# A change to a kernel

A Trainium2 kernel in raw Bass. Each change is traced through the code before it is run; then its result is given, and at the end why.

## The inputs

From the reference program:

~~~python
kernel_name = 'mk_xattn_ffn_d4_seqx_r8_a664a6'
~~~

The reference program's inputs, by name, type and shape:

~~~text
x: float32 [8, 128, 128]
ctx_1024: float32 [8, 128, 128]
mask_Bx1xSxS2_bk0: bool [8, 1, 128, 128]
L0_xattn_Wq: float32 [128, 128]
L0_xattn_Wk: float32 [128, 128]
L0_xattn_Wv: float32 [128, 128]
L0_xattn_Wo: float32 [128, 128]
L0_ffn_Ws: float32 [128, 8]
L0_ffn_bs: float32 [8]
L0_ffn_W1: float32 [8, 128, 512]
L0_ffn_b1: float32 [8, 512]
L0_ffn_W2: float32 [8, 512, 128]
L0_ffn_b2: float32 [8, 128]
L1_xattn_W_q: float32 [128, 128]
L1_xattn_W_k: float32 [128, 128]
L1_xattn_W_v: float32 [128, 128]
L1_xattn_W_proj: float32 [128, 128]
L1_xattn_b_proj: float32 [128]
L1_ffn_w_gate: float32 [384, 128]
L1_ffn_w_up: float32 [384, 128]
L1_ffn_w_down: float32 [128, 384]
L2_xattn_Wq: float32 [128, 128]
L2_xattn_bq: float32 [128]
L2_xattn_Wkv: float32 [128, 256]
L2_xattn_bkv: float32 [256]
L2_xattn_Wo: float32 [128, 128]
L2_xattn_bo: float32 [128]
L2_ffn_centroids: float32 [8, 128]
L2_ffn_ln_g: float32 [8, 128]
L2_ffn_ln_b: float32 [8, 128]
L2_ffn_W1: float32 [8, 128, 512]
L2_ffn_b1: float32 [8, 512]
L2_ffn_W2: float32 [8, 512, 128]
L2_ffn_b2: float32 [8, 128]
L3_xattn_Wq: float32 [16, 128, 8]
L3_xattn_bq: float32 [16, 8]
L3_xattn_Wk: float32 [16, 128, 8]
L3_xattn_bk: float32 [16, 8]
L3_xattn_Wv: float32 [16, 128, 8]
L3_xattn_bv: float32 [16, 8]
L3_xattn_Wo: float32 [128, 128]
L3_xattn_bo: float32 [128]
L3_ffn_routers: float32 [4, 128, 16]
L3_ffn_W1: float32 [16, 128, 512]
L3_ffn_W2: float32 [16, 512, 128]
~~~

## The kernel

This version passes the check below. Parts that the changes do not touch are left out, as marked.

~~~python
import concourse.bass as bass
from concourse import mybir
from contextlib import ExitStack
F32 = mybir.dt.float32
BF16 = mybir.dt.bfloat16
I32 = mybir.dt.int32
U32 = mybir.dt.uint32
U8 = mybir.dt.uint8
ALU = mybir.AluOpType
ACT = mybir.ActivationFunctionType
AX = mybir.AxisListType
P = 128
B = 8
# ... lines 14 to 22 left out
E8, E16 = 8, 16
# ... lines 24 to 31 left out
NT = 4
# ... lines 33 to 55 left out
        self.before, self.par = before, par
# ... lines 57 to 59 left out
    def all_stored(self, p):
        return 16 * (self.par[p] + (self.nb + 1 - p) // 2)
M0 = Mix(0, "gelu", E8, B, 0, (0, 0), 1, 0, 0, None)
M1 = Mix(2, "relu", E8, NG8, B, None, 5, 1, 1, 0)
MC = [Mix(3, "silu", E16, NG, B + NG8 + NG * i, None, 7 + i, 2 + i, 1 + i, 1 + i) for i in range(NT)]
TIE = -(2.0 ** -25)
def build(nc, a, out):
    ctx = ExitStack()
    with ctx:
        def sb(name, shape, dt=F32):
            return ctx.enter_context(nc.sbuf_tensor(name, shape, dt))
        sems = {}
        def S(name):
            if name not in sems:
                sems[name] = ctx.enter_context(nc.semaphore(name))
            return sems[name]
        def due(n):
            return not (isinstance(n, int) and n <= 0)
        x = sb("x", [P, B, D])
        xn = sb("xn", [P, B, D])
        xnT = sb("xnT", [P, B * P])
        ctxT = sb("ctxT", [P, B * P])
        KT = sb("KT", [P, 2, B, P])
        Va = sb("Va", [P, B, H, DH + 1])
        Qa = sb("Qa", [P, 2, P])
        Mp = sb("Mp", [P, H, ROWS])
        rs = sb("rs", [P, H])
        o_sb = sb("o_sb", [P, D])
        oT = sb("oT", [P, P])
        scr = sb("scr", [P, 3 * QC * B * P])
        PT = [scr[:, 0:2048].rearrange("p (c n) -> p c n", c=2), scr[:, 6144:8192].rearrange("p (c n) -> p c n", c=2)]
        QT = scr[:, 2048:4096].rearrange("p (c b q) -> p c b q", c=2, b=B)
        Km = scr[:, 4096:6144].rearrange("p (u c v k) -> p u c v k", u=2, c=2, v=HV)
        hot = scr[:, 4096:8192].bitcast(BF16).rearrange("p (e b s) -> p e b s", e=E8, b=B)
        probs = scr[:, 4096:5120].rearrange("p (b e k) -> p b e k", b=B, e=E8)
        prob1 = probs[:, :, :, 0]
        same = scr[:, 9152:9216].bitcast(BF16)
        above = scr[:, 8192:8704].bitcast(BF16)
        tv = scr[:, 8704:8704 + E8 * B * 5 // 2].bitcast(BF16).rearrange("p (e b n) -> p e b n", e=E8, b=B)
        prest = scr[:, 8896:8896 + B * E8].rearrange("p (e b) -> p e b", e=E8)
        ties = scr[:, 8960:8960 + 3 * B * E8].rearrange("p (n b e) -> p n b e", n=3, b=B)
# ... lines 101 to 106 stand in the diff
        wv = sb("wv", [P, 4, D])
        wo = sb("wo", [P, 4, D])
        bcol = sb("bcol", [P, 8, 2])
        bv = sb("bv", [P, 2, D])
        bo = sb("bo", [P, 3, D])
        ident = sb("ident", [P, P])
        identb = sb("identb", [P, P], BF16)
        tri = sb("tri", [P, P], BF16)
        ones = sb("ones", [P, P])
        onesb = sb("onesb", [P, P], BF16)
        hmask = sb("hmask", [P, HC])
        hmask4 = sb("hmask4", [P, HV])
        ind = sb("ind", [P, 2, 2, HC * P], BF16)
        half = sb("half", [P, B])
        spare = sb("spare", [P, 1])
        stats = sb("stats", [P, B, 6])
        mv = sb("mv", [P, B, 2])
        rstd = sb("rstd", [P, B])
        big = sb("big", [P, 4 * E8 * F])
        wraw = big[:, 2 * E8 * F:2 * E8 * F + 1280].rearrange("p (n d) -> p n d", n=10)
        wqr = big[:, 2 * E8 * F + 1280:2 * E8 * F + 2432].rearrange("p (n k) -> p n k", n=3)
        W1 = {0: big[:, 0:E8 * F], 2: big[:, 2 * E8 * F:3 * E8 * F], 3: big[:, 0:E16 * F]}
        W2 = {0: big[:, E8 * F:2 * E8 * F], 2: big[:, 3 * E8 * F:4 * E8 * F], 3: big[:, E16 * F:2 * E16 * F]}
        b1r = sb("b1r", [P, E8, F])
        b2r = sb("b2r", [P, E8, D])
        nb1 = sb("nb1", [P, FC + 1, E8])
        nbd = sb("nbd", [P, GS, FC + 1, 2])
        b28 = sb("b28", [E8, D])
        b2p = sb("b2p", [E8, D])
        lnT = sb("lnT", [P, 2, E8])
        b8 = sb("b8", [E8, F])
        e8w = sb("e8w", [E8, 3, D])
        rw = sb("rw", [P, 2, E8])
        rw16 = sb("rw16", [P, NT, E16])
        bs8 = sb("bs8", [P, E8])
        lg = sb("lg", [P, B * E16])
        lt = sb("lt", [P, B * E16])
        ohb = sb("ohb", [P, B * E16], BF16)
        r1 = sb("r1", [P, B])
        wtop = sb("wtop", [P, B])
        erev = sb("erev", [P, E16])
# ... lines 148 to 220 left out
        psum = ctx.enter_context(nc.psum_tensor("psum", [P, 8, 512], F32))
        bank = [psum[:, n, :] for n in range(8)]
# ... lines 223 to 322 left out
        def dve_attention(dve, link, L):
# ... lines 324 to 349 left out
                if L in OB:
                    link(dve, ins)
                    ins = dve.tensor_tensor(xi, xi, bo[:, OB[L], :], ALU.add)
                ins.then_inc(S("x_res"), 1)
            n = XL[L] + 1
            if L < 3:
                dve_values(dve, L)
            for i in range(-1, B + 2):
                ahead = i + 1 < B
                if 0 <= i < B:
                    shifted_queries(i)
                if ahead:
                    if L == 0:
                        zeros(i + 1, 0)
                    else:
                        maxima(i + 1, 0)
                if i > 2:
                    dve.wait_ge(S("x_res"), n0 + i - 2)
                    last = tile_stats(dve, [i - 3], x)
                if i == B:
                    part_variance(dve, link, n, 0, last)
                if i == B + 1:
                    normalise_tiles(dve, n, 0, x, xn, range(0, 4))
                if i > 1:
                    normalise(i - 2)
                if L == 0 and i == B - 1:
                    dve.wait_ge(S("ld_mask"), 16)
                    dve.tensor_scalar(fill[:, :, :], mask8[:, :, :], 1.0, -FILL, ALU.subtract, ALU.mult
                                      ).then_inc(S("fill_ready"), 1)
                if i == B + 1:
                    normalise_tiles(dve, n, 0, x, xn, range(4, 6))
                if ahead:
                    if L == 0:
                        maxima(i + 1, 0)
                        zeros(i + 1, 1)
                    if i < 0 or L > 0:
                        maxima(i + 1, 1)
                if i > 1:
                    residual(i - 2)
                if ahead and L == 0 and i >= 0:
                    maxima(i + 1, 1)
# ... lines 391 to 398 stand in the diff
                    ins.then_inc(S("xnT_ps"), 1)
        def pe_attention(pe, L):
            n0 = B * L
            if L == 1:
                pe.wait_ge(S("ld_wv"), 64)
                pe.wait_ge(S("fill_ready"), 1)
                pe.wait_ge(S("w_pad"), len(PAD))
                pe.wait_ge(S("wt_copied"), 1)
            if L == 2:
                pe.wait_ge(S("b2_folded"), 1)
            if L == 3:
                pe.wait_ge(S("y_ready"), M0.nb + M1.nb)
                pe.wait_ge(S("hT_copied"), M0.nb + M1.nb)
            def project(w, src, n):
                h, c = n // 2, n % 2
                return pe.matmul(bank[4 + n], w[:, L, HC * c:HC * c + HC, :].rearrange("p h r -> p (h r)"),
                                 src[:, 512 * h:512 * h + 512], start=True, stop=True)
            def scores(i, c):
                pe.wait_ge(S(f"km_ready{c}"), n0 + i + 1)
                if i > 1:
                    pe.wait_ge(S(f"exp{c}"), n0 + i - 1)
                if i == 1 and c == 1:
                    pe.wait_ge(S("max1"), n0 + 1)
                u = scores_unit(i, c)
                for r in range(2):
                    ins = pe.matmul(bank[u + r], QT[64 * r:64 * r + 64, c, i, :],
                                    Km[64 * r:64 * r + 64, i % 2, c, :, :].rearrange("p v k -> p (v k)"),
                                    start=True, stop=L > 1, skip_group_check=L < 2)
                if L == 1:
                    for r in range(2):
                        ins = pe.matmul(bank[u + r].rearrange("p (j k) -> p j k", j=4), identb[:, :],
                                        fill[:, i, :].unsqueeze(1).to_broadcast([P, 4, P]),
                                        start=False, stop=True, skip_group_check=True)
                ins.then_inc(S(f"scores{c}"), 1)
            def mask_zeros(i, c):
                pe.wait_ge(S(f"zeros{c}"), i + 1)
                u = scores_unit(i, c)
                for r in range(2):
                    ins = pe.matmul(bank[u + r], identb[:, :], ind[:, i % 2, c, 512 * r:512 * r + 512],
                                    start=False, stop=True, skip_group_check=True)
                ins.then_inc(S(f"masked{c}"), 1)
# ... lines 440 to 447 left out
            def weights(i, c):
# ... lines 449 to 457 left out
                for v in range(HV):
                    for r in range(2):
                        rows = slice(64 * r, 64 * r + 64)
                        ins = pe.matmul(bank[u + r][:, P * v:P * v + P], Km[rows, i % 2, c, v, :], Qa[rows, c, :],
                                        start=v == 0, stop=L > 1, skip_group_check=True)
                for r in range(2):
                    if L == 0:
                        for j in range(HV):
                            k = P * (HV * r + j)
                            ins = pe.matmul(bank[u + r][:, P * j:P * j + P], ind[:, i % 2, c, k:k + P], identb[:, :],
                                            start=False, stop=True, skip_group_check=True)
                    if L == 1:
                        ins = pe.matmul(bank[u + r].rearrange("p (j k) -> p j k", j=4), fill[:, i, :],
                                        identb[:, :].unsqueeze(1).to_broadcast([P, 4, P]),
                                        start=False, stop=True, skip_group_check=True)
# ... lines 473 to 500 left out
                for b in HALVES[n]:
                    pe.wait_ge(S("xn_ready"), XR[L] + b + 1)
                    ins = pe.transpose(bank[6 * n][:, P * (b % 4):P * (b % 4) + P], xn[:, b, :], ident[:, :])
                ins.then_inc(S("xnT_ps"), 1)
            def queries(n):
                pe.wait_ge(S("xnT_copied"), 2 * XT[L] + n // 2 + 1)
                pe.wait_ge(S("k_copied"), 4 * L + n + 1)
                project(wq, xnT, n).then_inc(S("q_ps"), 1)
            for n in range(2):
                project(wk, ctxT, n).then_inc(S("k_ps"), 1)
            for b in range(B):
                ins = pe.matmul(bank[2 + b // 4][:, P * (b % 4):P * (b % 4) + P], ctxT[:, P * b:P * b + P],
                                wv[:, L, :], start=True, stop=True)
                if b % 4 == 3:
                    ins.then_inc(S("v_ps"), 1)
            if L == 1:
                pe.wait_ge(S("x_combined"), 2)
            for n in range(2, 4):
                project(wk, ctxT, n).then_inc(S("k_ps"), 1)
            turn(0)
            queries(0)
            queries(1)
            pe.wait_ge(S("k_copied"), 4 * L + 3)
            turn(1)
            pe.wait_ge(S("q_copied"), 4 * L + 1)
            scores(0, 0)
            queries(2)
            pe.wait_ge(S("q_copied"), 4 * L + 2)
            pe.wait_ge(S("v_copied"), L + 1)
            scores(0, 1)
            queries(3)
            pe.wait_ge(S("q_copied"), 4 * L + 4)
            if L == 0:
                pe.wait_ge(S("consts"), 1)
                for c in range(2):
                    mask_zeros(0, c)
            for i in range(B + 2):
                here, ahead = i < B, i + 1 < B
                if here:
                    turn_maxima(i)
                if ahead:
# ... lines 542 to 547 stand in the diff
                    if L == 0:
                        mask_zeros(i + 1, 0)
                    scores(i + 1, 1)
                if 0 < i <= B:
                    attend(i - 1, 0)
                if i > 1:
# ... lines 554 to 561 stand in the diff
                    weights(i, 1)
        def steps(eng, nb, first, last, step):
            turns = (nb - 3) // 4
            for j in range(first, 2):
                step(j, j % 2, lambda d, j=j: 0 <= j + d < nb)
            with eng.Fori(0, turns) as t:
                for p in range(4):
                    step(2 + 4 * t + p, p % 2, lambda d: True)
            for j in range(2 + 4 * turns, last):
                step(j, j % 2, lambda d, j=j: 0 <= j + d < nb)
        def expert(eng, m, j):
            return j
        def pe_blocks(pe, m):
            n0 = m.before
            w1, w2 = W1[m.layer], W2[m.layer]
            def tokens(j, p):
                pe.wait_ge(S(f"gathered{p}"), m.stored(j, p) + 16)
                if due(n0 + j):
                    pe.wait_ge(S("xsT_copied"), n0 + j)
                pe.transpose(bank[0][:, 0:P], xs[:, p, :], ident[:, :]).then_inc(S("xsT_ps"), 1)
            def hidden(j, p):
                e = expert(pe, m, j)
                pe.wait_ge(S("xsT_copied"), n0 + j + 1)
                pe.matmul(bank[1], xsT[:, p, :], w1[:, bass.ds(e * F, F)], start=True, stop=True
                          ).then_inc(S("h_ps"), 1)
            def transposes(j):
                pe.wait_ge(S("h_ready"), n0 + j + 1)
                if due(n0 + j):
                    pe.wait_ge(S("hT_copied"), n0 + j)
                for c in range(FC):
                    ins = pe.transpose(bank[2][:, P * c:P * c + P], hs[:, P * c:P * c + P], ident[:, :])
                ins.then_inc(S("hT_ps"), 1)
            def combine(j, p):
                pe.wait_ge(S("y_ready"), n0 + j + 1)
                for b in range(B):
                    ins = pe.matmul(bank[6 + b // 4][:, P * (b % 4):P * (b % 4) + P], oh[:, p, P * b:P * b + P],
                                    ys[:, p, :], start=False, stop=True, skip_group_check=True)
                ins.then_inc(S("combined"), 1)
            def outputs(j, p):
                e = expert(pe, m, j)
                pe.wait_ge(S("hT_copied"), n0 + j + 1)
# ... lines 603 to 669 left out
        def pe_logits(pe, k, router, E, tiles=range(B)):
            for b in tiles:
                if b % 4 == 0:
                    pe.wait_ge(S("xnT_copied"), 2 * k.xt + b // 4 + 1)
                ins = pe.matmul(bank[4][:, E * b:E * b + E], xnT[:, P * b:P * b + P], router, start=True, stop=True)
            if b == B - 1:
                ins.then_inc(S("logits"), 1)
        def pe_counts(pe, k, E):
            pe.wait_ge(S("onehot"), k.route + 1)
            pe_prefix(pe, E).then_inc(S("counts"), 1)
        def pe_prefix(pe, E):
            pe.matmul(bank[5][:, 0:B * E], tri[:, :], ohb[:, 0:B * E], start=True, stop=False)
            for b in range(B - 1):
                n = B - 1 - b
                pe.matmul(bank[5][:, E * b + E:B * E].rearrange("p (b e) -> p b e", b=n), onesb[:, :],
                          ohb[:, E * b:E * b + E].unsqueeze(1).to_broadcast([P, n, E]),
                          start=False, stop=b == B - 2)
            for b in range(B):
                ins = pe.matmul(bank[5][:, 256:256 + E], onesb[:, :], ohb[:, E * b:E * b + E],
                                start=b == 0, stop=b == B - 1)
            return ins
        def dve_softmax(dve, link, k, E, bias=None):
            v = lambda t: t[:, 0:B * E].rearrange("p (b e) -> p b e", b=B)
            dve.wait_ge(S("logits"), k.logits + 1)
            if bias is None:
                link(dve, dve.tensor_copy(lg[:, 0:B * E], bank[4][:, 0:B * E]))
            else:
                link(dve, dve.tensor_tensor(v(lg), v(bank[4]), bias.unsqueeze(1).to_broadcast([P, B, E]), ALU.add))
            link(dve, dve.tensor_reduce(r1[:, :].unsqueeze(2), v(lg), AX.X, ALU.max))
            dve.tensor_tensor(v(lg), v(lg), r1[:, :].unsqueeze(2).to_broadcast([P, B, E]), ALU.subtract
                              ).then_inc(S("logits_shifted"), 1)
            dve.wait_ge(S("logits_exp"), k.exps + 1)
            link(dve, dve.tensor_reduce(r1[:, :].unsqueeze(2), v(lt), AX.X, ALU.add))
            link(dve, dve.reciprocal(r1[:, :], r1[:, :]))
            r1w = r1[:, :].unsqueeze(2).to_broadcast([P, B, E]).unsqueeze(3).to_broadcast([P, B, E, ROWS])
            return dve.tensor_tensor(probs, v(lt).unsqueeze(3).to_broadcast([P, B, E, ROWS]), r1w, ALU.mult)
        def act_softmax(act, k, E):
            act.wait_ge(S("logits_shifted"), k.exps + 1)
            act.activation(lt[:, 0:B * E], lg[:, 0:B * E], ACT.Exp).then_inc(S("logits_exp"), 1)
            if E == E16:
# ... lines 710 to 715 stand in the diff
            for b in range(B):
                ins = pe.transpose(bank[6 + b // 4][:, P * (b % 4):P * (b % 4) + P],
                                   probs[:, b, :, :].rearrange("p e k -> p (e k)"), ident[:, :])
            ins.then_inc(S("probsT"), 1)
            pe.wait_ge(S("tokens_numbered"), 2)
            for r in range(len(BITS)):
                pe.wait_ge(S("enough"), r + 1)
                pe.matmul(bank[4][:, 64 + r:65 + r], same[:, :], enough[:, :], start=True, stop=True
                          ).then_inc(S("digit_ps"), 1)
            pe.wait_ge(S("pick_step"), 1)
            pe.transpose(bank[4][:, P:2 * P], low.bitcast(F32).to_broadcast([P, P]), ident[:, :]
                         ).then_inc(S("pick_ps"), 1)
            pe.wait_ge(S("wq4T"), 3)
            pe.wait_ge(S("e8w_copied"), 1)
            pe.wait_ge(S("wt_copied"), 1)
            pe.wait_ge(S("pick_step"), 2)
            pe_prefix(pe, E16).then_inc(S("pick_ps"), 1)
            pe.wait_ge(S("tokens_numbered"), 3)
            for e in range(E8):
                pe.wait_ge(S("pick_step"), e + 3)
                if e > 1:
                    pe.wait_ge(S("indices"), e - 1)
                for b in range(B):
# ... lines 739 to 744 stand in the diff
            dve_softmax(dve, link, M0, E8, bs8[:, :]).then_inc(S("probs"), 1)
            for r, bit in enumerate(BITS):
                dve.tensor_scalar(kv[:, r:r + 1], iotp[:, :], ROWS - 1 if r + 1 < len(BITS) else 3, bit,
                                  ALU.bitwise_and, ALU.logical_shift_left)
            link(dve, dve.memset(low, 0))
            rows = psum[:, 6:8, :].rearrange("p a n -> p (a n)")
            dve.wait_ge(S("probsT"), 1)
            for r, bit in enumerate(BITS):
                step = 2.0 ** bit
                last = r + 1 == len(BITS)
                limit = kv[:, 0:1] if r == 0 else cand
                link(dve, dve.tensor_scalar(above, rows, limit.bitcast(F32), None, ALU.is_ge, ALU.add,
                                            accum_out=cnt[:, :]))
                dve.tensor_scalar(enough[:, :], cnt[:, :], CAP - 0.5, 0.25 if last else step, ALU.is_ge, ALU.mult
                                  ).then_inc(S("enough"), 1)
                if not last:
                    link(dve, dve.tensor_tensor(base, low, kv[:, r + 1:r + 2], ALU.bitwise_or))
                dve.wait_ge(S("digit_ps"), r + 1)
                link(dve, dve.tensor_scalar(delta, bank[4][:, 64 + r:65 + r], -step, None, ALU.add))
                if not last:
                    link(dve, dve.tensor_tensor(cand, base, delta, ALU.bitwise_or))
                ins = dve.tensor_tensor(low, low, delta, ALU.bitwise_or)
                if last:
                    ins.then_inc(S("pick_step"), 1)
                else:
                    link(dve, ins)
            dve.memset(psum[:, 6:8, :], 0.0).then_inc(S("sums_clear"), 1)
            over = ohb[:, :].rearrange("p (b g e) -> p b g e", b=B, g=2)
            dve.wait_ge(S("pick_ps"), 1)
            limits = bank[4][:, P:2 * P].rearrange("p (e k) -> p e k", e=E8)[:, :, 0].unsqueeze(1).to_broadcast([P, B, E8])
            dve.tensor_tensor(over[:, :, 0, :], prob1, limits, ALU.is_gt)
            dve.tensor_tensor(over[:, :, 1, :], prob1, limits, ALU.is_equal).then_inc(S("pick_step"), 1)
            dve.wait_ge(S("pick_ps"), 2)
            ahead = bank[5][:, 0:P].rearrange("p (b g e) -> p b g e", b=B, g=2)
            link(dve, dve.tensor_scalar(c1[:, 0:E8], bank[5][:, 256:256 + E8], -1.0, float(CAP), ALU.mult, ALU.add))
            need = c1[:, 0:E8].unsqueeze(1).to_broadcast([P, B, E8])
            dve.tensor_tensor(ties[:, 0], ahead[:, :, 1, :], need, ALU.min)
            link(dve, dve.tensor_tensor(ties[:, 1], ahead[:, :, 1, :], need, ALU.is_lt))
            dve.tensor_tensor(ties[:, 1], ties[:, 1], over[:, :, 1, :], ALU.mult)
            link(dve, dve.scalar_tensor_tensor(ties[:, 0], ties[:, 0], 2.0 * P, ahead[:, :, 0, :], ALU.add, ALU.add))
# ... lines 785 to 994 left out
            act.wait_ge(S("act_step"), QC + 2)
            act.activation(QV[:, 2, :], QV[:, 2, :], ACT.Identity, bias=unmagic).then_inc(S("act_scaled"), 1)
            act.wait_ge(S("b2_folded_ps"), 1)
            act.activation(b2p[:, :], bank[6][0:E8, P:P + D], ACT.Copy).then_inc(S("b2_folded"), 1)
        def pool_quantised(pool):
            pool.memset(hT[:, :], 0.0).then_inc(S("b1z_clear"), 1)
            for c in range(1, QC):
                pool.wait_ge(S("gate_taken" if c == 1 else "gate2_taken"), 2 if c == 1 else 1)
                pool.tensor_scalar(QG[:, c, :], QG[:, c, :], MAGIC, None, ALU.subtract).then_inc(S("gate_whole"), 1)
            for c in range(QC):
                pool.wait_ge(S("up_taken"), c + 1)
                pool.tensor_scalar(QU[:, c, :], QU[:, c, :], MAGIC, None, ALU.subtract).then_inc(S("up_whole"), 1)
        def pe_quantised(pe):
            def fold_b1(experts):
                p = lambda c, e: bank[6][:, E8 * c + e:E8 * c + e + 1]
                for c in range(FC if experts[0] == 0 else 0):
                    pe.matmul(bank[6][:, E8 * c:E8 * c + E8], b8[:, P * c:P * c + P], ident[0:E8, 0:E8],
                              start=c == 0, stop=False, skip_group_check=True)
                for e in experts:
                    for c in range(FC):
                        ins = pe.matmul(p(c, e), W1[2][:, F * e + P * c:F * e + P * c + P], lnT[:, 1, e:e + 1],
                                        start=False, stop=True, skip_group_check=True)
                if experts[-1] == E8 - 1:
                    ins.then_inc(S("b1_folded_ps"), 1)
            def fold_b2(experts):
                y = bank[6][0:E8, P:P + D]
                for e in experts:
                    if e == 0:
                        pe.wait_ge(S("b1_copied"), 1)
                        pe.matmul(y, ident[0:E8, 0:E8], b28[:, :], start=True, stop=False, skip_group_check=True)
                    for c in range(FC):
                        ins = pe.matmul(y, b1z[:, c, e, E8 - 1 - e:2 * E8 - 1 - e], W2[2][:, F * e + P * c:F * e + P * c + D],
                                        start=False, stop=e == E8 - 1 and c == FC - 1, skip_group_check=True)
                    if e == E8 - 1:
                        ins.then_inc(S("b2_folded_ps"), 1)
            def product(which, n):
                c, k, h = GU[n]
                pe.matmul(bank[k], wqT[:, which, P * c:P * c + P], xnT[:, 512 * h:512 * h + 512], start=True, stop=True
                          ).then_inc(S("gu_ps"), 1)
            pe.wait_ge(S("ld_e2"), 16 * (1 + FC))
            pe.wait_ge(S("ld_b2"), 32)
# ... lines 1036 to 1049 stand in the diff
                else:
                    pe.wait_ge(S("gate2_taken"), 1)
# ... lines 1052 to 1062 stand in the diff
                else:
                    pe.wait_ge(S("act_scaled"), 3)
                for b in range(B):
                    ins = pe.matmul(bank[b // 4][:, P * (b % 4):P * (b % 4) + P], QV[:, c, P * b:P * b + P],
                                    wqT[:, 2, P * c:P * c + P], start=c == 0 and b % 4 == 0, stop=c == QC - 1,
                                    skip_group_check=True)
                    if c == QC - 1 and b % 4 == 3:
                        ins.then_inc(S("down_ps"), 1)
        LAY = [M1] + MC
        def order(li):
            return ORDER if li >= 0 else ORDER8
        def chain_group(li, g):
            return LAY[li + 1].before + g
        def static(li, g):
            return order(li)[g] < GS
        def at(li, d):
            return order(li).index(GS + d)
        def staged(li, d):
            return GS * (li + 1) + d + 1
        def rows_in(li, g):
            n = g // XG + 1
            if li >= 0:
                n += NG // XG * li + (NG8 - g % XG + XG - 1) // XG
            return 16 * n
        def staged_experts(engine, li, d):
            _, e = nc.values_load_multi_w_load_instructions(
                be[0:1, 2 * d:2 * d + 2], engines=[engine], min_val=0, max_val=LAY[li + 1].E - 1,
                skip_runtime_bounds_check_because="a count of at most E experts, clamped to E - 1 when written")
            return e
        def sp_chain(sp, li):
            sp.wait_ge(S("rows_out"), 16 * (LAY[li + 1].before + LAY[li + 1].nb - B))
            for n in range(2):
                sp.dma_start(yt[:, 4 * n:4 * n + 4, :],
                             to_d[li + 1][512 * n:512 * n + 512, :].rearrange("(b p) d -> p b d", p=P)
                             ).then_inc(S(f"yt_ld{n}"), 16)
        def act_chain(act, li):
            k = LAY[li + 1]
            act_xnT(act, k.xt)
            if li >= 0:
                act_softmax(act, k, E16)
            else:
# ... lines 1104 to 1180 left out
        def dve_chain(dve, link, li):
# ... lines 1182 to 1248 left out
            def next_weights():
                dve.wait_ge(S("exp_summed"), li + 1)
                link(dve, dve.reciprocal(wtop[:, :], wrest[:, :]))
                if li == NT - 1:
# ... lines 1253 to 1310 left out
            ready = [max(at(li, d) - 3, at(li, d - len(W1d)) + 1 if d >= len(W1d) else 0) for d in range(GS)]
            stage(0)
            copy_xsT(0)
            for t in range(k.nb + 1):
                if t > 0:
                    copy_hT(t - 1)
                if t + 1 < k.nb:
                    copy_xsT(t + 1)
                for d in range(1, GS):
                    if ready[d] == t:
                        stage(d)
            if li < 0:
                dve.wait_ge(S("x_plus"), 3)
                dve_values(dve, 3)
                def add(n):
                    dve.wait_ge(S(f"yt_ld{n}"), 16)
                    h = slice(4 * n, 4 * n + 4)
                    link(dve, dve.tensor_tensor(x[:, h, :], x[:, h, :], yt[:, h, :], ALU.add))
                sum_and_normalise(dve, link, XL[3], add)
            if li == NT - 1:
                for n in range(2):
                    dve.wait_ge(S(f"yt_ld{n}"), 16 * (NT + 1))
                    h = slice(4 * n, 4 * n + 4)
                    link(dve, dve.tensor_tensor(yt[:, h, :], yt[:, h, :],
                                                wtop[:, h].unsqueeze(2).to_broadcast([P, 4, D]), ALU.mult))
                    dve.tensor_tensor(x[:, h, :], x[:, h, :], yt[:, h, :], ALU.add).then_inc(S("x_final"), 1)
        def pe_chain(pe, li):
            k = LAY[li + 1]
            def weights(w, ring, g, u):
                q = order(li)[g]
                if q < GS:
                    return w[k.layer][:, F * (2 * q + u):F * (2 * q + u) + F]
                return ring[(q - GS) % len(ring)][:, F * u:F * u + F]
            for n in range(2):
                half_tiles = range(4 * n, 4 * n + 4)
                if li > 0:
                    pe.wait_ge(S(f"yt_ld{n}"), 16 * (li + 1))
                for b in half_tiles:
                    if li <= 0:
                        pe.wait_ge(S("xn_ready"), (8 if li == 0 else 5) * B + b + 1)
                    ins = pe.transpose(bank[n][:, P * (b % 4):P * (b % 4) + P], (yt if li > 0 else xn)[:, b, :], ident[:, :])
# ... lines 1352 to 1359 stand in the diff
                                    identb[:, :], start=True, stop=True)
                    if b % 4 == 3:
                        ins.then_inc(S("ohT_ps"), 1)
                pe.wait_ge(S("b2_folded"), 1)
                for b in range(B):
                    pe.wait_ge(S("ohT_copied"), b // 4 + 1)
                    ins = pe.matmul(bank[6 + b // 4][:, P * (b % 4):P * (b % 4) + P], ohT[:, P * b:P * b + P], b2p[:, :],
                                    start=True, stop=True)
                    if b % 4 == 3:
                        ins.then_inc(S("bias_ps"), 1)
            pe.wait_ge(S("lane1_ready"), k.route + 1)
            pe.wait_ge(S("tokg_ready"), k.route + 1)
            for n in range(2):
                pe.matmul(bank[4][:, 256:256 + NG], identb[:, :], blank[:, n, :], start=n == 0, stop=False)
            for b in range(B):
                for n in range(2):
                    ins = pe.matmul(bank[4][:, 256:256 + NG], lane1[:, b, :], tokg[:, b, n, :],
                                    start=False, stop=b == B - 1 and n == 1)
            ins.then_inc(S("tok_ps"), 1)
            if li > 0:
                pe.wait_ge(S("wg_ready"), li)
                for b in range(B):
# ... lines 1382 to 1387 stand in the diff
                pe.wait_ge(S("bias_copied"), 2)
            def tokens(g):
                n = chain_group(li, g)
                pe.wait_ge(S(f"rows_in{g % XG}"), rows_in(li, g))
                pe.wait_ge(S("xsT_copied"), n)
                pe.transpose(bank[0][:, 0:P], xsg[:, g % XG, :], ident[:, :]).then_inc(S("xsT_ps"), 1)
            def hidden(g):
                n = chain_group(li, g)
                if not static(li, g):
                    pe.wait_ge(S("w1_staged"), staged(li, order(li)[g] - GS))
                pe.wait_ge(S("xsT_copied"), n + 1)
                if g > 1:
                    pe.wait_ge(S("h_ready"), n - 1)
                for u in range(2):
                    rows = slice(SB * u, SB * u + SB)
                    ins = pe.matmul(bank[1 + g % 2][rows, :], xsT[:, g % 2, rows],
                                    weights(W1, W1d, g, u), start=True, stop=True)
                ins.then_inc(S("h_ps"), 1)
            def transposes(g):
                n = chain_group(li, g)
                pe.wait_ge(S("h_ready"), n + 1)
                if g > 1:
                    pe.wait_ge(S("hT_copied"), n - 1)
                for c in range(FC):
                    ins = pe.transpose(bank[[3, 6][g % 2]][:, P * c:P * c + P], hsg[:, g % 2, P * c:P * c + P],
                                       ident[:, :])
                ins.then_inc(S("hT_ps"), 1)
            def outputs(g):
                n = chain_group(li, g)
                pe.wait_ge(S("hT_copied"), n + 1)
                if not static(li, g):
                    pe.wait_ge(S("w2_staged"), staged(li, order(li)[g] - GS))
                if g > 1:
                    pe.wait_ge(S("y_ready"), n - 1)
                for c in range(FC):
                    for u in range(2):
                        ins = pe.matmul(bank[[5, 7][g % 2]][SB * u:SB * u + SB, 0:D],
                                        hTg[:, g % 2, P * c + SB * u:P * c + SB * u + SB],
                                        weights(W2, W2d, g, u)[:, P * c:P * c + D],
                                        start=c == 0, stop=c == FC - 1, skip_group_check=True)
                ins.then_inc(S("y_ps"), 1)
            tokens(0)
            for t in range(k.nb + 2):
                if t < k.nb:
                    hidden(t)
                if 0 < t <= k.nb:
                    transposes(t - 1)
                if t + 1 < k.nb:
# ... lines 1436 to 1441 stand in the diff
            sp.dma_start(W1[L].rearrange("p (e f) -> p e f", e=E8), a[k + "W1"].rearrange("e d f -> d e f")
                         ).then_inc(S(f"ld_e{L}"), 16)
            for c in range(FC):
                sp.dma_start(W2[L].rearrange("p (e c d) -> p e c d", e=E8, c=FC)[:, :, c, :],
                             a[k + "W2"][:, P * c:P * c + P, :].rearrange("e p d -> p e d")
                             ).then_inc(S(f"ld_e{L}"), 16)
        @block.sync
        def _(sp):
            row = lambda ap: ap.rearrange("(a n) -> a n", a=1)
            hdk = lambda ap: ap.rearrange("h d k -> d h k")
            hc = lambda ap: ap.rearrange("(c h d) -> c h d", c=2, d=DH)
            sp.dma_start(craw, a["ctx_1024"].rearrange("b p d -> p b d")).then_inc(S("ld_ctx"), 16)
            sp.wait_ge(S("brow_clear"), 1)
            for n, ap in ((2, hc(a["L2_xattn_bq"])), (6, hc(a["L2_xattn_bkv"][0:D])),
                          (3, a["L3_xattn_bq"].rearrange("(c h) d -> c h d", c=2)),
                          (7, a["L3_xattn_bk"].rearrange("(c h) d -> c h d", c=2))):
                sp.dma_start(brow[2 * n:2 * n + 2, :, 0:DH], ap).then_inc(S("ld_brow"), 16)
            sp.dma_start(wv[:, 0, :], a["L0_xattn_Wv"]).then_inc(S("ld_wv0"), 16)
            sp.dma_start(wo[:, 0, :], a["L0_xattn_Wo"]).then_inc(S("ld_wv0"), 16)
            for n, k in enumerate(["w_gate", "w_up"]):
                sp.dma_start(wqr[:, n, :].rearrange("p (t i) -> p t i", t=QC),
                             a["L1_ffn_" + k].rearrange("(t p) i -> p t i", p=P)).then_inc(S("ld_wqr"), 16)
            sp.dma_start(wqr[:, 2, :], a["L1_ffn_w_down"]).then_inc(S("ld_wqr"), 16)
            sp.dma_start(mask8[:, :, :], a["mask_Bx1xSxS2_bk0"].rearrange("b a q k -> q (a b) k")
                         ).then_inc(S("ld_mask"), 16)
            k = "L0_ffn_"
            sp.dma_start(rw[:, 0, :], a[k + "Ws"]).then_inc(S("ld_b0"), 16)
            sp.dma_start(bs8[:, :], row(a[k + "bs"]).to_broadcast([P, E8])).then_inc(S("ld_b0"), 16)
            for n, k in enumerate(["W_q", "W_k", "W_v", "W_proj"]):
                sp.dma_start(wraw[:, 6 + n, :], a["L1_xattn_" + k]).then_inc(S("ld_wt"), 16)
            for n, k in enumerate(["ln_g", "ln_b", "centroids"]):
                sp.dma_start(e8w[:, n, :], a["L2_ffn_" + k]).then_inc(S("ld_e8w"), 16)
            sp.dma_start(wraw[:, 2, :], a["L2_xattn_Wq"]).then_inc(S("ld_w"), 16)
            sp.dma_start(wraw[:, 3, :], a["L2_xattn_Wkv"][:, 0:D]).then_inc(S("ld_w"), 16)
            for n, k in ((4, "L3_xattn_Wq"), (5, "L3_xattn_Wk")):
                sp.dma_start(wraw[:, n, :].rearrange("p (h k) -> p h k", h=H), hdk(a[k])).then_inc(S("ld_w"), 16)
            sp.dma_start(wv[:, 2, :], a["L2_xattn_Wkv"][:, D:2 * D]).then_inc(S("ld_wv"), 16)
            sp.dma_start(wv[:, 3, :].rearrange("p (h k) -> p h k", h=H), hdk(a["L3_xattn_Wv"])).then_inc(S("ld_wv"), 16)
            sp.dma_start(wo[:, 2, :], a["L2_xattn_Wo"]).then_inc(S("ld_wv"), 16)
            sp.dma_start(wo[:, 3, :], a["L3_xattn_Wo"]).then_inc(S("ld_wv"), 16)
            sp.dma_start(bv[:, 0, :], row(a["L2_xattn_bkv"][D:2 * D]).to_broadcast([P, D])).then_inc(S("ld_bo"), 16)
# ... lines 1483 to 1517 left out
            for li in range(NT):
# ... lines 1519 to 1525 left out
        def _(pool):
# ... lines 1527 to 1533 left out
            pool.affine_select(out=ident[:, :], in_=ident[:, :], compare_op=ALU.not_equal, fill=1.0,
# ... lines 1535 to 1548 left out
            link(pool, pool.affine_select(out=hmask[:, :], in_=hmask[:, :], compare_op=ALU.is_ge, fill=0.0, base=0,
                                          pattern=[[-ROWS, HC]], channel_multiplier=1))
            link(pool, pool.affine_select(out=hmask[:, :], in_=hmask[:, :], compare_op=ALU.is_ge, fill=0.0,
# ... lines 1552 to 1554 left out
            pool.tensor_copy(identb[:, :], ident[:, :]).then_inc(S("consts"), 1)
# ... lines 1556 to 1560 left out
            link(pool, pool.affine_select(out=tri[:, :], in_=tri[:, :], compare_op=ALU.is_gt, fill=0.0, base=0,
# ... lines 1562 to 1571 left out
            for L in range(4):
# ... lines 1573 to 1591 left out
                if L == 3:
                    for li in range(NT):
                        pool_chain(pool, li)
        @block.scalar
        def _(act):
# ... lines 1597 to 1605 left out
            for L in range(4):
# ... lines 1607 to 1616 left out
                if L == 3:
                    for li in range(NT):
                        act_chain(act, li)
        @block.vector
        def _(dve):
            link = Link(S("dve_step"))
            dve.wait_ge(S("ld_x"), 16)
            for L in range(4):
# ... lines 1625 to 1638 left out
                if L == 3:
                    for li in range(NT):
                        dve_chain(dve, link, li)
        @block.tensor
        def _(pe):
# ... lines 1644 to 1657 left out
            for L in range(4):
# ... lines 1659 to 1667 left out
                if L == 3:
                    for li in range(NT):
# ... lines 1670 to 1672 left out
ENDED = [range(0, 6), range(6, 8)]
PARTS = [[range(B)], ENDED, HALVES, ENDED, HALVES, ENDED, [range(B)], HALVES, ENDED]
# ... lines 1675 to 1693 left out
~~~

## The check

Each version is built for the chip and then run in the instruction-level simulator with its race detector on. The run must end, and the outputs must be finite and agree with the reference within bounds. A version can fail by a data race, a semaphore race, a deadlock, NaN or inf, wrong values, a read of memory that it has not written, or a refusal by the build. The simulator fills memory that was never written with NaN and refuses most reads of bytes that still belong to an earlier tile.

## Change 1, to the kernel above

~~~diff
--- before.py
+++ after.py
@@ -101,6 +101,7 @@
         brow = scr[0:2 * 8, 4096:4096 + P].rearrange("p (h r) -> p h r", h=HC)
         craw = scr[:, 0:B * D].rearrange("p (b d) -> p b d", b=B)
         fill = sb("fill", [P, B, P], BF16)
+        spareb = fill[:, 0:4, :].rearrange("p b k -> p (b k)")
         mask8 = sb("mask8", [P, B, P], U8)
         wq = sb("wq", [P, 4, H, ROWS])
         wk = sb("wk", [P, 4, H, ROWS])
@@ -391,8 +392,16 @@
             dve.wait_ge(S("x_res"), n0 + B)
             part_variance(dve, link, n, 1, tile_stats(dve, [B - 1], x))
             normalise_tiles(dve, n, 1, x, xn, PARTS[n][1])
+        def unread(pe, b, n):
+            for _ in range(n):
+                pe.matmul(bank[b], identb[:, :], spareb, start=True, stop=True)
+        def unread_beside(pe, n):
+            for _ in range(n):
+                pe.matmul(bank[6][:, 256:512], identb[:, :], spareb[:, 0:256], start=False, stop=True, skip_group_check=True)
         def pe_xnT(pe, m, ready, n):
             for b in range(B):
+                if b == ENDED[0].stop:
+                    unread(pe, 5, 5)
                 pe.wait_ge(S(ready), n + b + 1)
                 ins = pe.transpose(bank[b // 4][:, P * (b % 4):P * (b % 4) + P], xn[:, b, :], ident[:, :])
                 if b % 4 == 3:
@@ -542,6 +551,8 @@
                     scores(i + 1, 0)
                 if i > 1:
                     turn_outputs(i - 2)
+                if i > B:
+                    unread(pe, 5, 3)
                 if here:
                     weights(i, 0)
                 if ahead:
@@ -554,8 +565,12 @@
                     out_transpose(i - 2)
                 if 0 < i <= B:
                     attend(i - 1, 1)
+                if i == B + 1:
+                    unread(pe, 5, 1)
                 if i > 1:
                     out_project(i - 2)
+                if i >= B:
+                    unread(pe, 5, 2)
                 if ahead and L == 0:
                     mask_zeros(i + 1, 1)
                 if here:
@@ -710,6 +725,7 @@
                 act.activation(spare[:, :], half[:, 0:1], ACT.Silu)
         def pe_choice(pe):
             pe_xnT(pe, 1, "xn_ready", B)
+            unread(pe, 5, 3)
             pe_logits(pe, M0, rw[:, 0, :], E8)
             pe_later_weights(pe)
             pe.wait_ge(S("probs"), 1)
@@ -739,6 +755,9 @@
                     ins = pe.matmul(bank[5 - e % 2][:, 320 + 5 * e:325 + 5 * e], hot[:, e, b, :], tv[:, e, b, :],
                                     start=b == 0, stop=b == B - 1)
                 ins.then_inc(S("pick_ps"), 1)
+                if e >= 2:
+                    unread(pe, 3, 4)
+            unread(pe, 3, 4)
             pe.wait_ge(S("sums_clear"), 1)
             pe_blocks(pe, M0)
         def dve_choice(dve, link):
@@ -1036,14 +1055,14 @@
             pe.wait_ge(S("oU_copied"), 2 * B)
             pe_xnT(pe, 3, "xn_ready", 3 * B)
             pe_scale(pe, 0)
-            fold_b1(range(0, 1))
+            unread_beside(pe, 6)
             pe.wait_ge(S("wq4T"), 3)
             for n in range(6):
                 if n % 3 == 0:
                     pe.wait_ge(S("xnT_copied"), 7 + n // 3)
                 product(0, n)
             pe_scale(pe, 1)
-            fold_b1(range(1, 2))
+            unread_beside(pe, 8)
             for c in range(QC):
                 if c < 2:
                     pe.wait_ge(S("gate_taken"), c + 1)
@@ -1052,11 +1071,11 @@
                 product(1, c)
                 product(1, c + 3)
             pe_scale(pe, 2)
-            fold_b1(range(2, E8))
+            fold_b1(range(E8))
             pe_scale(pe, 3)
-            fold_b2(range(0, 6))
+            fold_b2(range(E8))
             pe_scale(pe, 4)
-            fold_b2(range(6, E8))
+            unread_beside(pe, 10)
             for c in range(QC):
                 if c < 2:
                     pe.wait_ge(S("o_whole"), c + 1)
@@ -1352,8 +1371,13 @@
                 ins.then_inc(S("xnT_ps"), 1)
             if li == 0:
                 pe.wait_ge(S("ld_rw16"), 16)
+            spare_bank = 6 if li >= 0 else 2
+            unread(pe, 5, 2 if li > 0 else 3)
             pe_logits(pe, k, rw16[:, li, :] if li >= 0 else rw[:, 1, :], k.E)
+            unread(pe, spare_bank, 10 if li >= 0 else 4)
             pe_counts(pe, k, k.E)
+            if li >= 0:
+                unread(pe, 6, 18)
             if li < 0:
                 for b in range(B):
                     ins = pe.matmul(bank[6 + b // 4][0:E8, P * (b % 4):P * (b % 4) + P], ohb[:, E8 * b:E8 * b + E8],
@@ -1382,6 +1406,7 @@
                     ins = pe.matmul(bank[5][:, 384:384 + 3 * NG], lane1[:, b, :], wg[:, b, :, :].rearrange("p g n -> p (g n)"),
                                     start=b == 0, stop=b == B - 1)
                 ins.then_inc(S("wslot_ps"), 1)
+            unread(pe, spare_bank, 8)
             if li == 0:
                 pe.wait_ge(S("ld_e3"), 16 * (1 + FC))
             if li < 0:
@@ -1436,6 +1461,8 @@
                     tokens(t + 1)
                 if t > 1:
                     outputs(t - 2)
+            if 0 <= li < NT - 1:
+                unread(pe, 6, 24)
         block = ctx.enter_context(nc.Block())
         def load_experts(sp, L):
             k = f"L{L}_ffn_"
~~~

### Trace

1. The diff, hunk by hunk:
 - `spareb`: a view of `fill[:, 0:4, :]`, [128, 512] bf16. No new space.
 - `unread(pe, b, n)`: n full-bank matmuls with `start=True`. `unread_beside(pe, n)`: n matmuls into `bank[6][:, 256:512]` with `start=False`.
 - `pe_xnT`: five matmuls into bank 5 before tile 6.
 - `pe_attention`: bank 5, at i = 8 and i = 9 only.
 - `pe_choice`: bank 5 before the logits, and bank 3 in and after the `hot` loop.
 - `pe_quantised`: `fold_b1` and `fold_b2` become one call each. `unread_beside` runs 6, 8 and 10 times in the freed places.
 - `pe_chain`: bank 5 before the logits, `spare_bank` (6 or 2) after logits and `wslot_ps`, bank 6 after counts, and bank 6 at the chain's end.
 No semaphore is added.

2. Operands. `identb` is [128,128] bf16 and `spareb` is [128,512] bf16. The output is 512 fp32, which is 2 KiB, one bank. The Trainium skill allows 512 output columns per matmul. `ENDED` is a module global defined after `build`, but it is read when `build` is called. `ENDED[0].stop` is 6, so the test fires once in `range(B)`.

3. Is `fill` written before its first read? The writer is DVE, at L = 0 and i = 7: `dve.tensor_scalar(fill[:, :, :], ...).then_inc(S("fill_ready"), 1)`. The explicit PE wait is only at L = 1. The first new read is at L = 0, i = 8, behind `turn_outputs(6)`, `out_transpose(6)` and `out_project(6)`. DVE runs `normalise(6)` in its own trip i = 8, after the `fill` write of trip 7. PE cannot run `out_transpose(6)` until that normalise signals, and the queue is FIFO. The wait line inside `out_transpose` is left out, but the data dependency needs it. The first tile of L = 0 has no earlier `unread`, since trips 0 to 7 fail `i >= B`. No printed line rewrites `fill` later.

4. Bank 5 in attention. At i = 8, `attend(7, 0)` and `attend(7, 1)` come before `unread(pe, 5, 2)`. They consume the exponentials of tile 7, so the last score reads are past. The banks of `attend` and `out_project` are in left-out lines, so no conflict can be shown there.

5. `pe_choice`. The `hot` loop alternates `bank[5 - e % 2]`, so banks 5 and 4 are live. The filler uses bank 3, which no printed line there reads. The bank 5 filler precedes `pe_prefix`, which rewrites bank 5 with `start=True`. In that loop `pe.wait_ge(S("indices"), e - 1)` holds e = 2 until e = 0 has been read, although the columns 320 + 5e differ. This shows waits kept per bank rather than per column.

6. `pe_chain`, end filler: `unread(pe, 6, 24)`. Bank 6 holds odd-g transposes. The last `outputs(nb - 1)` waits `hT_copied` at n + 1 for the last group, so every copy out of bank 6 is over. For the next li, bank 5 is touched after the `yt_ld` waits, which need all rows stored and hence `y` read. At li = 0 the `xn_ready` waits do that work. At li < 0 the spare bank is 2, because bank 6 carries the `ohT` and bias products; `hidden` reaches bank 2 only at g = 1, on the same queue. After counts, the filler goes to bank 6 while DVE reads bank 5. Separate banks close these.

7. `pe_quantised`, first two fillers. `unread_beside(pe, 6)` and `(pe, 8)` stand where `fold_b1` pieces already wrote bank 6. No fold result is in bank 6 yet. Could their bits spoil `fold_b1`? Its c = 0 matmul has `start=True`, which by the Trainium skill clears the bits of the whole bank for the written quadrants. The columns also differ (0 upward against 256 to 511). Numbers are safe.

8. Merged folds. `fold_b1(range(E8))` takes both the c loop (`experts[0] == 0`) and the increment (`experts[-1] == E8 - 1`), so `b1_folded_ps` rises once. `fold_b2(range(E8))` keeps `pe.wait_ge(S("b1_copied"), 1)` at e = 0, so its writes follow the copy of b1. The last matmul, e = 7 and c = FC - 1, increments `b2_folded_ps`. Counts stay the same.

9. Third filler. New order: `fold_b2(range(E8))`, `pe_scale(pe, 4)`, `unread_beside(pe, 10)`. Who reads bank 6 after `b2_folded_ps`? ACT: `act.wait_ge(S("b2_folded_ps"), 1)` then `act.activation(b2p[:, :], bank[6][0:E8, P:P + D], ACT.Copy).then_inc(S("b2_folded"), 1)`. That read covers partitions 0 to 7, columns 128 to 255. The filler writes partitions 0 to 127, columns 256 to 511, of the same bank, so quadrant 0 is shared.

10. Is there an order between them? ACT's read needs the fold's increment, which precedes the ten matmuls. Nothing shown makes ACT wait for the ten to end. In the other direction PE would have to wait `b2_folded`; the printed PE waits on it are `if L == 2: pe.wait_ge(S("b2_folded"), 1)` and one in `pe_chain`, both later. The following `o_whole` and `act_scaled` waits come after the filler. ACT also holds for `act_step` at QC + 2, which may delay it in practice, but that wait does not name the filler. The body of `pe_scale` is left out; it runs before the filler and cannot order a read behind it.

11. Do disjoint columns excuse this? The Trainium skill says that two engines in one bank and quadrant at once raise a collision whether or not the bytes are the same. In the old order `fold_b2(range(6, E8))` was PE's last printed bank 6 access there, so the pair is new.

12. Weighing. The `fill` read, the merged counts and the chain fillers close. The attention bank 5 writes rest on left-out lines. The standing fault is the ten matmuls into bank 6 against ACT's copy of `b2p`: unordered, same bank and quadrant. Values would stay right if the bank went unchecked, since the columns are disjoint. The forecast is a reported PSUM bank conflict, with some doubt because ACT's own waits may separate the two in time.

Verdict before the run: it fails with a data race (chance of passing: 36 in 100).

### Result

The version failed with a data race.

~~~text
PsumBankConflict: PSUM bank conflict (core 0): Activation READ(psum) and the earlier PE WRITE(psum) both use PSUM bank 6, partitions 0-31, and nothing orders them: the earlier instruction is PE instruction #1433 and engine Activation is only synchronized with PE instructions through #1423.
Prior Instruction I-7868 :  PE Matmult out=[dt.float32@psum_set+3328:[[4096, 128], [1, 256]]] in=[dt.bfloat16@fill_set:[[1024, 128], [1, 256]], dt.bfloat16@identb_set:[[128, 128], [1, 128]]] start_tensor_calc=False stop_tensor_calc=True tile_size=(128, 128) tile_position=(0, 0) 
Current Instruction I-1408 : ACT Activation wait:S[b2_folded_ps]>=1 out=[dt.float32@b2p_set:[[128, 8], [1, 128]]] in=[dt.float32@psum_set+3200:[[4096, 8], [1, 128]], 0, 1, 0] func=ActivationFunctionType.Copy  update:S[b2_folded]++1
~~~

## Trying a fix

Steps 9 and 10 found it: the prior write at +3328 is `unread_beside(pe, 10)`; ACT's `b2p` copy reads +3200. PE #1433 is its tenth matmul; ACT, after its `b2_folded_ps` wait, is only synchronized with PE through #1423. The ten must precede that increment, so one expert's fold moves behind them.

~~~diff
--- before.py
+++ after.py
@@ -1074,7 +1074,8 @@
             fold_b1(range(E8))
             pe_scale(pe, 3)
-            fold_b2(range(E8))
+            fold_b2(range(E8 - 1))
             pe_scale(pe, 4)
             unread_beside(pe, 10)
+            fold_b2(range(E8 - 1, E8))
             for c in range(QC):
                 if c < 2:
~~~

The last expert's final matmul still raises `b2_folded_ps` once, now after all ten fillers, so ACT's wait covers them. The fillers use `start=False` and columns 256 to 511, leaving the partial sum in columns 128 to 255 and its bits alone. The start and the `b1_copied` wait stay at e = 0. The main risk is a later conflict in the chain fillers or in layer 3, which this stop may have hidden. Chance of passing: 83 in 100.

The patched version passed the check.

The run confirms that ACT's `b2p` copy is now ordered behind the ten fillers; no chip ran the patched version. This cures the fault without a new wait, because the increment itself now follows the fillers. It gives up the single `fold_b2(range(E8))` call and any overlap of that copy with the fillers. The chain fillers and layer 3, named as the main risk, raised no report. Two statements before the run went too far. The message does not say that PE #1433 is the tenth filler: `pe_scale(pe, 4)` stands between the increment and the fillers, and its body is left out. Nor must the ten precede the increment: a PE wait on `b2_folded` before them would also have ordered the pair.

## Why change 1 failed

The deciding rule is the Trainium skill's page on PSUM: two engines may not touch one bank and 32-partition quadrant at once, whichever columns they use. Before the change, `fold_b2(range(6, E8))` stood after `pe_scale(pe, 4)`, and its last matmul carried the increment that ACT awaits, so the bank 6 writes printed there came before that increment.

On a chip, an overlap in time raises `PSUM_COLLISION` and the read mostly returns wrong data, by the Trainium skill, so this is harm and not only a checker's objection. That overlap is not run.

The trace in hindsight. The forecast of a failure was right. Steps 9 and 10 decided it, and step 11 gave the bank and quadrant rule. One remark in step 12 is false: "Values would stay right if the bank went unchecked, since the columns are disjoint". By the Trainium skill a colliding read mostly gets wrong data even at disjoint columns. The doubt in step 12 that "ACT's own waits may separate the two in time" is settled for the checker: nothing orders them. Step 4 rested on left-out lines for `attend` and `out_project`, and step 10 on the left-out body of `pe_scale`. The patched version keeps all the fillers and passed, so the check found no conflict in the others.

To carry over. When filler matmuls are put after the matmul whose increment releases a reader on another engine, check that they use a different PSUM bank, or quadrant, from the one that reader copies, or put them before that increment, or make their engine wait for the reader's own completion first; disjoint columns are not enough.
